# A change to a kernel

A Trainium2 kernel in Tile for eight cores. Each change is traced through the code before it is run; then its result is given, and at the end why.

## The inputs

From the reference program:

~~~python
kernel_name = 'mk_decoder_postln_d1_seqx_r4_565eb8'
~~~

The reference program's inputs, by name, type and shape, before any split over the cores:

~~~text
x: bfloat16 [8, 512, 256]
ctx_1024: bfloat16 [8, 512, 256]
L0_attn_Wq: bfloat16 [256, 256]
L0_attn_bq: bfloat16 [256]
L0_attn_Wk: bfloat16 [256, 64]
L0_attn_bk: bfloat16 [64]
L0_attn_Wv: bfloat16 [256, 64]
L0_attn_bv: bfloat16 [64]
L0_attn_Wo: bfloat16 [256, 256]
L0_attn_bo: bfloat16 [256]
L0_xattn_W_Q: bfloat16 [16, 256, 64]
L0_xattn_W_K: bfloat16 [16, 256, 64]
L0_xattn_W_V: bfloat16 [16, 256, 64]
L0_xattn_W_O: bfloat16 [16, 64, 256]
L0_xattn_b_Q: bfloat16 [16, 64]
L0_xattn_b_K: bfloat16 [16, 64]
L0_xattn_b_V: bfloat16 [16, 64]
L0_xattn_b_O: bfloat16 [256]
L0_ffn_gate_w: bfloat16 [256, 64]
L0_ffn_shared_gate_w: bfloat16 [256, 1]
L0_ffn_shared_gate_up_w: bfloat16 [256, 1024]
L0_ffn_shared_down_w: bfloat16 [512, 256]
L0_ffn_expert_gate_up_w: bfloat16 [64, 256, 256]
L0_ffn_expert_down_w: bfloat16 [64, 128, 256]
~~~

## The kernel

This version passes the check below.

~~~python
import numpy as np
import concourse.bass as bass
from concourse import mybir
BF = mybir.dt.bfloat16
F32 = mybir.dt.float32
I32 = mybir.dt.int32
AF = mybir.ActivationFunctionType
ALU = mybir.AluOpType
AX = mybir.AxisListType.X
GROUPS = [list(range(8))]
MAGIC = 12582912.0
_ALL = ("core_a", "core_b", "hbm")
DUMP = None
def input_shard_spec():
    return {
        "x": (_ALL, None, None),
        "ctx_1024": (_ALL, None, None),
        "L0_ffn_expert_gate_up_w": (_ALL, None, None),
        "L0_ffn_expert_down_w": (_ALL, None, None),
    }
def _constants():
    p = np.arange(128)
    ident = np.eye(128, dtype=np.float32)
    negge = -(p[:, None] >= p[None, :]).astype(np.float32)
    ones = np.ones((128, 128), np.float32)
    reset = np.ones((128, 8, 32), np.float32)
    reset[:, :, 0] = 0
    iolo = np.broadcast_to(np.arange(16)[:, None], (16, 8)).reshape(1, 128)
    iohi = np.broadcast_to(np.arange(8)[:, None], (8, 8)).reshape(1, 64)
    tval = np.broadcast_to(np.arange(32)[:, None], (32, 64)).reshape(1, 2048)
    dmask = (p[:, None] % 8 == np.arange(8)[None, :]).astype(np.float32)
    lomask = (p[:, None] // 8 == np.arange(16)[None, :]).astype(np.float32)
    e128 = np.broadcast_to((128 * np.arange(8))[:, None], (8, 32)).reshape(1, 256)
    own = 128 * np.arange(8)[None, :] + p[:, None] + 128
    pcol = p[:, None].astype(np.float32)
    parts = dict(ident=ident, negge=negge, ones=ones, dmask=dmask, lomask=lomask,
                 iolo=np.broadcast_to(iolo, (128, 128)), iohi=np.broadcast_to(iohi, (128, 64)),
                 tval=np.broadcast_to(tval, (128, 2048)))
    parts32 = dict(reset=reset.reshape(128, 256), e128=np.broadcast_to(e128, (128, 256)), own=own, pcol=pcol,
                   ident=ident)
    return parts, parts32
def kernel(tc, ins, outs):
    nc = tc.nc
    import ml_dtypes
    from contextlib import ExitStack
    V, S, G, T, SY = nc.vector, nc.scalar, nc.gpsimd, nc.tensor, nc.sync
    out = outs[0]
    I = lambda n: ins[n]
    with ExitStack() as es:
        cp = es.enter_context(tc.tile_pool(name="const", bufs=1))
        wk = es.enter_context(tc.tile_pool(name="work", bufs=2))
        att = ExitStack()
        apool = att.enter_context(tc.tile_pool(name="attn", bufs=1))
        cur = {"p": apool}
        keep = {"x2r", "x2b", "x2T", "gw", "sgu", "sdn", "egu", "edn", "zeros", "nhalf", "k16", "k32"}
        pp = att.enter_context(tc.tile_pool(name="probs", bufs=6))
        ps = es.enter_context(tc.tile_pool(name="ps_s", bufs=2, space=bass.MemoryType.PSUM))
        pa = es.enter_context(tc.tile_pool(name="ps_a", bufs=2, space=bass.MemoryType.PSUM))
        pfl = es.enter_context(tc.tile_pool(name="ps_f", bufs=1, space=bass.MemoryType.PSUM))
        pc = es.enter_context(tc.tile_pool(name="ps_c", bufs=1, space=bass.MemoryType.PSUM))
        class _Alternate:
            n = 0
            def tile(self, shape, dt, name):
                self.n += 1
                return (pfl, pc)[self.n % 2].tile(shape, dt, name=name)
        pm = _Alternate()
        dr = es.enter_context(tc.tile_pool(name="dram", bufs=1, space=bass.MemoryType.DRAM))
        def ct(name, shape, dt=BF):
            return (cp if name in keep else cur["p"]).tile(shape, dt, name=name)
        def load(name, shape, src, dt=BF, eng=None):
            t = ct(name, shape, dt)
            (eng or SY).dma_start(out=t[:], in_=src)
            return t
        def dump(name, ap):
            if DUMP is not None:
                DUMP(nc, name, ap)
        c16, c32 = _constants()
        n16 = sum(v.shape[1] for v in c16.values())
        n32 = sum(v.shape[1] for v in c32.values())
        cat16 = np.concatenate([np.asarray(v, np.float32) for v in c16.values()], 1).astype(ml_dtypes.bfloat16)
        cat32 = np.concatenate([np.asarray(v, np.float32) for v in c32.values()], 1).astype(np.float32)
        keep.update({"gw", "zeros"})
        d16 = nc.inline_tensor(cat16, name="cat16")
        d32 = nc.inline_tensor(cat32, name="cat32")
        k16 = ct("k16", [128, n16])
        k32 = ct("k32", [128, n32], F32)
        x_sb = load("x_sb", [128, 4, 256], I("x")[:, :, :].rearrange("o (i p) h -> p (o i) h", p=128))
        S.dma_start(out=k16[:, 0:128], in_=d16[:, 0:128])
        warm = ct("warm", [1, 1], F32)
        V.memset(warm[:], 0.0)
        S.activation(out=warm[:], in_=warm[:], func=AF.Exp)
        wq = load("wq", [128, 2, 256], I("L0_attn_Wq")[:, :].rearrange("(a p) n -> p a n", p=128))
        wkk = load("wkk", [128, 2, 64], I("L0_attn_Wk")[:, :].rearrange("(a p) n -> p a n", p=128), eng=S)
        wv = load("wv", [128, 2, 64], I("L0_attn_Wv")[:, :].rearrange("(a p) n -> p a n", p=128), eng=S)
        K16, o = {}, 0
        for k, v in c16.items():
            K16[k] = k16[:, o:o + v.shape[1]]
            o += v.shape[1]
        K32, o = {}, 0
        for k, v in c32.items():
            K32[k] = k32[:, o:o + v.shape[1]]
            o += v.shape[1]
        ident = K16["ident"]
        br = ct("br", [32, 128])
        G.memset(br[:], 0.0)
        G.dma_start(out=br[0:4, :].rearrange("g (h c) -> g h c", c=32)[:, :, 0:16],
                    in_=I("L0_attn_bq")[:].rearrange("(h g d) -> g h d", h=4, g=4))
        G.dma_start(out=br[4:5, :].rearrange("g (h c) -> g h c", c=32)[:, :, 0:16],
                    in_=I("L0_attn_bk")[:].rearrange("(g h d) -> g h d", g=1, h=4))
        br2 = ct("br2", [32, 128])
        G.memset(br2[:], 0.0)
        wqp = ct("wqp", [128, 2, 4, 4, 32])
        G.memset(wqp[:].bitcast(mybir.dt.uint32), 0)
        wkp = ct("wkp", [128, 2, 4, 32])
        G.memset(wkp[:].bitcast(mybir.dt.uint32), 0)
        bv = load("bv", [128, 64], I("L0_attn_bv")[:].partition_broadcast(128), eng=G)
        kTp = ct("kTp", [128, 4, 512])
        G.memset(kTp[:].bitcast(mybir.dt.uint32), 0)
        KT = ct("KT", [128, 16, 512])
        S.dma_start(out=br2[0:8, :], in_=I("L0_xattn_b_Q")[:, :].rearrange("(a b) e -> a (b e)", b=2))
        S.dma_start(out=br2[8:16, :], in_=I("L0_xattn_b_K")[:, :].rearrange("(a b) e -> a (b e)", b=2))
        c_sb = load("c_sb", [128, 4, 256], I("ctx_1024")[:, :, :].rearrange("o (i p) h -> p (o i) h", p=128))
        bo = load("bo", [128, 256], I("L0_attn_bo")[:].partition_broadcast(128), eng=G)
        WK = ct("WK", [128, 2, 16, 64])
        for a in range(2):
            SY.dma_start(out=WK[:, a], in_=I("L0_xattn_W_K")[:, a * 128:(a + 1) * 128, :].rearrange("h p e -> p h e"))
        wo = load("wo", [128, 2, 256], I("L0_attn_Wo")[:, :].rearrange("(a p) n -> p a n", p=128))
        WV = ct("WV", [128, 2, 16, 64])
        for a in range(2):
            SY.dma_start(out=WV[:, a], in_=I("L0_xattn_W_V")[:, a * 128:(a + 1) * 128, :].rearrange("h p e -> p h e"))
        bV = load("bV", [128, 1024], I("L0_xattn_b_V")[:, :].rearrange("h e -> (h e)").partition_broadcast(128), eng=G)
        WQ = ct("WQ", [128, 2, 16, 64])
        for a in range(2):
            SY.dma_start(out=WQ[:, a], in_=I("L0_xattn_W_Q")[:, a * 128:(a + 1) * 128, :].rearrange("h p e -> p h e"))
        for hf in range(2):
            G.memset(KT[64 - 64 * hf:128 - 64 * hf, :, :].rearrange("p (a b) k -> p a b k", b=2)[:, :, hf, :], 0.0)
        WO = load("WO", [128, 8, 256], I("L0_xattn_W_O")[:, :, :].rearrange("(a b) e d -> (b e) a d", b=2))
        bO = load("bO", [128, 256], I("L0_xattn_b_O")[:].partition_broadcast(128), eng=G)
        gw = ct("gw", [128, 2, 65])
        SY.dma_start(out=gw[:, :, 0:64], in_=I("L0_ffn_gate_w")[:, :].rearrange("(a p) n -> p a n", p=128))
        with nc.allow_non_contiguous_dma(reason="256 elements"):
            SY.dma_start(out=gw[:, :, 64:65], in_=I("L0_ffn_shared_gate_w")[:, :].rearrange("(a p) n -> p a n", p=128))
        sgu = load("sgu", [128, 2, 1024], I("L0_ffn_shared_gate_up_w")[:, :].rearrange("(a p) n -> p a n", p=128))
        sdn = load("sdn", [128, 4, 256], I("L0_ffn_shared_down_w")[:, :].rearrange("(a p) n -> p a n", p=128))
        SY.dma_start(out=k32[:], in_=d32[:, :])
        SY.dma_start(out=k16[:, 128:], in_=d16[:, 128:])
        egu = load("egu", [128, 8, 2, 256], I("L0_ffn_expert_gate_up_w")[:, :, :].rearrange("e (a p) n -> p e a n", p=128))
        edn = load("edn", [128, 8, 256], I("L0_ffn_expert_down_w")[:, :, :].rearrange("e p n -> p e n"))
        ydram = dr.tile([4096, 256], BF, name="ydram")
        xtab = dr.tile([4096, 256], BF, name="xtab")
        zeros = ct("zeros", [128, 2048])
        G.memset(zeros[:].bitcast(mybir.dt.uint32), 0)
        for j in range(4):
            SY.dma_start(out=ydram[:].rearrange("(j p r) h -> j p (r h)", j=4, p=128)[j], in_=zeros[:])
        nhalf = ct("nhalf", [128, 4], F32)
        V.memset(nhalf[:], -0.5)
        def layernorm(src, dsts, name):
            st = wk.tile([128, 6], F32, name=name + "_st")
            V.bn_stats(out=st[:], in_=src)
            mv = wk.tile([128, 2], F32, name=name + "_mv")
            V.bn_aggr(out=mv[:], in_=st[:])
            ve = wk.tile([128, 1], F32, name=name + "_ve")
            V.tensor_scalar(out=ve[:], in0=mv[:, 1:2], scalar1=1e-5, scalar2=None, op0=ALU.add)
            rs = wk.tile([128, 1], F32, name=name + "_rs")
            G.tensor_tensor(out=rs[:], in0=ve[:], in1=nhalf[:, 0:1], op=ALU.pow)
            for d in dsts:
                V.tensor_scalar(out=d, in0=src, scalar1=mv[:, 0:1], scalar2=rs[:], op0=ALU.subtract, op1=ALU.mult)
        xT = ct("xT", [128, 2, 512])
        cT = ct("cT", [128, 2, 512])
        bcols = ct("bcols", [128, 32], F32)
        bcol2 = ct("bcol2", [128, 32], F32)
        qT = ct("qT", [128, 4, 512])
        va = ct("va", [128, 4, 4, 17])
        V.memset(va[:, :, :, 16:17], 1.0)
        xb = ct("xb", [128, 4, 256], F32)
        x1r = ct("x1r", [128, 4, 256], F32)
        x1T = ct("x1T", [128, 2, 512])
        VA = ct("VA", [128, 4, 16, 65])
        V.memset(VA[:, :, :, 64:65], 1.0)
        QT = ct("QT", [128, 8, 512])
        Z2 = ct("Z2", [128, 4, 16, 64])
        x2r = ct("x2r", [128, 4, 256], F32)
        x2b = ct("x2b", [128, 4, 256])
        x2T = ct("x2T", [128, 2, 512])
        rl = ct("rl", [128, 2, 4, 16, 1], F32)
        def transpose_in(src, dst, a, pool, act=False):
            t = pool.tile([128, 512], BF, name="m")
            for i in range(4):
                T.transpose(t[:, i * 128:(i + 1) * 128], src[:, i, a * 128:(a + 1) * 128], ident)
            if act:
                S.activation(out=dst[:, a, :], in_=t[:], func=AF.Copy)
            else:
                V.tensor_copy(out=dst[:, a, :], in_=t[:])
        def bias2():
            t = pc.tile([128, 32], BF, name="m")
            T.transpose(t[:], br2[:], ident[0:32, 0:32])
            V.tensor_copy(out=bcol2[:], in_=t[:])
        def q1proj(g, hf, pool, act=False):
            t = pool.tile([128, 256], F32, name="m")
            for a in range(2):
                T.matmul(t[:], wqp[:, a, g, :, :], xT[:, a, hf * 256:(hf + 1) * 256], start=a == 0, stop=a == 1)
            o = qT[:, g, hf * 256:(hf + 1) * 256]
            if act:
                S.activation(out=o, in_=t[:], func=AF.Identity, bias=bcols[:, g:g + 1])
            else:
                V.tensor_scalar(out=o, in0=t[:], scalar1=bcols[:, g:g + 1], scalar2=None, op0=ALU.add)
        def v1proj():
            t = pc.tile([128, 4, 64], F32, name="m")
            for kb in range(4):
                for a in range(2):
                    T.matmul(t[:, kb, :], xT[:, a, kb * 128:(kb + 1) * 128], wv[:, a, :], start=a == 0, stop=a == 1)
            V.tensor_tensor(out=va[:, :, :, 0:16], in0=t[:].rearrange("p k (h d) -> p k h d", h=4),
                            in1=bv[:].rearrange("p (o h d) -> p o h d", o=1, h=4).to_broadcast([128, 4, 4, 16]), op=ALU.add)
        open_ = {}
        def kproj(hp, a, pool):
            if a == 0:
                open_["k", hp] = pool.tile([128, 512], F32, name="m")
            t = open_["k", hp]
            T.matmul(t[:], WK[:, a, 2 * hp:2 * hp + 2, :], cT[:, a, :], start=a == 0, stop=a == 1)
            if a == 1:
                kt = wk.tile([128, 512], BF, name="kt")
                V.tensor_scalar(out=kt[:], in0=t[:], scalar1=bcol2[:, 8 + hp:9 + hp], scalar2=None, op0=ALU.add)
                for h2 in range(2):
                    r = slice(64 * h2, 64 * h2 + 64)
                    G.tensor_copy(out=KT[r, 2 * hp + h2, :], in_=kt[r, :])
        def vproj(kb, hf, a, pool):
            if a == 0:
                open_["v", kb, hf] = pool.tile([128, 512], F32, name="m")
            t = open_["v", kb, hf]
            T.matmul(t[:], cT[:, a, kb * 128:(kb + 1) * 128], WV[:, a, 8 * hf:8 * hf + 8, :], start=a == 0, stop=a == 1)
            if a == 1:
                V.tensor_tensor(out=VA[:, kb, 8 * hf:8 * hf + 8, 0:64], in0=t[:].rearrange("p (h e) -> p h e", e=64),
                                in1=bV[:, hf * 512:(hf + 1) * 512].rearrange("p (h e) -> p h e", e=64), op=ALU.add)
        def qproj(q0, n, part, half, pool):
            m = 512 // n
            if half == 0:
                open_["q", q0, part] = pool.tile([128, m, n], F32, name="m")
            t = open_["q", q0, part]
            for j in range(half * m // 2, (half + 1) * m // 2):
                hp = part * m + j
                for a in range(2):
                    T.matmul(t[:, j, :], WQ[:, a, 2 * hp:2 * hp + 2, :], x1T[:, a, q0:q0 + n], start=a == 0, stop=a == 1)
            if half == 1:
                V.tensor_tensor(out=QT[:, part * m:part * m + m, q0:q0 + n], in0=t[:],
                                in1=bcol2[:, part * m:part * m + m].rearrange("p (j o) -> p j o", o=1).to_broadcast([128, m, n]), op=ALU.add)
        acc1 = {}
        class Step1:
            lag = 0
            def __init__(self, tiles, g, h0):
                self.tiles, self.g, self.h0 = tiles, g, h0
                self.nq, self.nh = 128 * len(tiles), 2 // len(tiles)
            def scores(self):
                q0 = self.tiles[0] * 128
                st = ps.tile([128, self.nh, 4, self.nq], F32, name="s")
                for h in range(self.nh):
                    for kb in range(4):
                        T.matmul(st[:, h, kb, :], kTp[:, self.h0 + h, kb * 128:(kb + 1) * 128], qT[:, self.g, q0:q0 + self.nq], start=True, stop=True)
                self.p = pp.tile([128, self.nh, 4, self.nq], BF, name="p")
                S.activation(out=self.p[:], in_=st[:], func=AF.Exp, scale=0.25)
            def values(self):
                if self.g == 0 and self.h0 == 0:
                    for i in self.tiles:
                        acc1[i] = pa.tile([128, 272], F32, name="acc")
                for h in range(self.nh):
                    c = (self.g * 4 + self.h0 + h) * 17
                    for n_, i in enumerate(self.tiles):
                        for kb in range(4):
                            T.matmul(acc1[i][:, c:c + 17], self.p[:, h, kb, n_ * 128:(n_ + 1) * 128], va[:, kb, self.h0 + h, :],
                                     start=kb == 0, stop=kb == 3)
        class Step2:
            lag = 1
            def __init__(self, tiles, hp):
                self.tiles, self.hp = tiles, hp
                self.base = tiles[0] * 128
                self.pieces, o = [], 0
                for kb in range(tiles[-1] + 1):
                    q0 = max(0, kb * 128 - self.base)
                    self.pieces.append((kb, q0, 128 * len(tiles) - q0, o))
                    o += 128 * len(tiles) - q0
                self.o = o
            def scores(self):
                st = ps.tile([128, 2, 512], F32, name="s")
                self.p = p = pp.tile([128, 2, 512], BF, name="p")
                for h2 in range(2):
                    for kb, q0, n, c in self.pieces:
                        T.matmul(st[:, h2, c:c + n], KT[:, 2 * self.hp + h2, kb * 128:(kb + 1) * 128],
                                 QT[:, self.hp, self.base + q0:self.base + q0 + n], start=True, stop=True)
                S.activation(out=p[:, :, 0:self.o], in_=st[:, :, 0:self.o], func=AF.Exp, scale=0.125)
                for kb, q0, n, c in self.pieces:
                    d = kb * 128 - self.base
                    if d >= 0:
                        b = c + d - q0
                        G.affine_select(out=p[:, :, b:b + 128], in_=p[:, :, b:b + 128], pattern=[[0, 2], [1, 128]],
                                        compare_op=ALU.is_ge, fill=0.0, base=0, channel_multiplier=-1)
            def values(self):
                nt = len(self.tiles)
                per = 2 // nt
                if self.hp % per == 0:
                    acc1["c"] = pa.tile([128, nt, 2 * per, 65], F32, name="acc")
                acc = acc1["c"]
                for h2 in range(2):
                    hl = (self.hp % per) * 2 + h2
                    for n_, i in enumerate(self.tiles):
                        for kb, q0, n, c in self.pieces[:i + 1]:
                            b = c + n_ * 128 - q0
                            T.matmul(acc[:, n_, hl, :], self.p[:, h2, b:b + 128], VA[:, kb, 2 * self.hp + h2, :], start=kb == 0, stop=kb == i)
                if self.hp % per == per - 1:
                    h0 = 2 * (self.hp - per + 1)
                    t0 = self.tiles[0]
                    r = rl[:, 1, t0:t0 + nt, h0:h0 + 2 * per, :]
                    V.reciprocal(out=r, in_=acc[:, :, :, 64:65])
                    V.tensor_tensor(out=Z2[:, t0:t0 + nt, h0:h0 + 2 * per, :], in0=acc[:, :, :, 0:64],
                                    in1=r.to_broadcast([128, nt, 2 * per, 64]), op=ALU.mult)
        tmp = {}
        def post1a(i):
            a3 = acc1[i][:].rearrange("p (h c) -> p h c", c=17)
            V.reciprocal(out=rl[:, 0, i], in_=a3[:, :, 16:17])
            z = wk.tile([128, 16, 16], BF, name="z1")
            V.tensor_tensor(out=z[:], in0=a3[:, :, 0:16], in1=rl[:, 0, i].to_broadcast([128, 16, 16]), op=ALU.mult)
            zf = z[:].rearrange("p h d -> p (h d)")
            t = pc.tile([128, 2, 128], BF, name="m")
            for a in range(2):
                T.transpose(t[:, a, :], zf[:, a * 128:(a + 1) * 128], ident)
            tmp["zT", i] = wk.tile([128, 2, 128], BF, name="zT1")
            V.tensor_copy(out=tmp["zT", i][:], in_=t[:])
        def post1b(i):
            o_ = pc.tile([128, 256], F32, name="m")
            for a in range(2):
                T.matmul(o_[:], tmp["zT", i][:, a, :], wo[:, a, :], start=a == 0, stop=a == 1)
            pre = wk.tile([128, 256], F32, name="pre")
            V.tensor_tensor(out=pre[:], in0=o_[:], in1=xb[:, i, :], op=ALU.add)
            tmp["x", i] = wk.tile([128, 256], BF, name="x1b")
            layernorm(pre[:], [tmp["x", i][:], x1r[:, i, :]], "ln1")
            G.tensor_tensor(out=x1r[:, i, :], in0=x1r[:, i, :], in1=bO[:], op=ALU.add)
        def post1c(i):
            t = pc.tile([128, 2, 128], BF, name="m")
            for a in range(2):
                T.transpose(t[:, a, :], tmp["x", i][:, a * 128:(a + 1) * 128], ident)
            V.tensor_copy(out=x1T[:, :, i * 128:(i + 1) * 128], in_=t[:])
        def post2a(i):
            zf = Z2[:, i, :, :].rearrange("p h e -> p (h e)")
            t = pc.tile([128, 8, 128], BF, name="m")
            for a in range(8):
                T.transpose(t[:, a, :], zf[:, a * 128:(a + 1) * 128], ident)
            tmp["zT", i] = wk.tile([128, 8, 128], BF, name="zT2")
            V.tensor_copy(out=tmp["zT", i][:], in_=t[:])
        def post2b(i):
            o_ = pc.tile([128, 256], F32, name="m")
            for a in range(8):
                T.matmul(o_[:], tmp["zT", i][:, a, :], WO[:, a, :], start=a == 0, stop=a == 7)
            pre = wk.tile([128, 256], F32, name="pre")
            V.tensor_tensor(out=pre[:], in0=o_[:], in1=x1r[:, i, :], op=ALU.add)
            layernorm(pre[:], [x2b[:, i, :], x2r[:, i, :]], "ln1")
        def post2c(i):
            t = pc.tile([128, 2, 128], BF, name="m")
            for a in range(2):
                T.transpose(t[:, a, :], x2b[:, i, a * 128:(a + 1) * 128], ident)
            V.tensor_copy(out=x2T[:, :, i * 128:(i + 1) * 128], in_=t[:])
        fill = {}
        def at(n, f, *a):
            fill.setdefault(n, []).append((f, a))
        at(0, q1proj, 1, 0, pc)
        at(1, q1proj, 2, 0, pfl)
        at(2, q1proj, 3, 0, pc)
        at(2, transpose_in, c_sb, cT, 0, pfl)
        at(3, transpose_in, c_sb, cT, 1, pc)
        at(3, bias2)
        for g in range(4):
            at(5 + 2 * g, q1proj, g, 1, pc)
        def halves(n, f, *a):
            at(n, f, *a, 0, pfl)
            at(n + 1, f, *a, 1, pfl)
        for i in range(6):
            halves(4 + 2 * i, kproj, i)
        halves(16, vproj, 0, 0)
        halves(18, vproj, 1, 0)
        for i in range(6, 8):
            halves(20 + 2 * i - 12, kproj, i)
        for i in range(4):
            halves(24 + 2 * i, qproj, 0, 256, i)
        halves(32, vproj, 0, 1)
        halves(34, vproj, 1, 1)
        halves(36, qproj, 256, 128, 0)
        halves(38, qproj, 256, 128, 1)
        halves(40, vproj, 2, 0)
        halves(42, qproj, 384, 128, 0)
        halves(44, vproj, 2, 1)
        halves(46, qproj, 384, 128, 1)
        halves(48, vproj, 3, 0)
        halves(50, vproj, 3, 1)
        for i, (a_, b_, c_) in enumerate(((16, 18, 21), (17, 19, 22), (24, 26, 29), (32, 34, 37))):
            at(a_, post1a, i)
            at(b_, post1b, i)
            at(c_, post1c, i)
        for i, (a_, b_, c_) in enumerate(((43, 44, 47), (45, 46, 49), (51, 52, 55))):
            at(a_, post2a, i)
            at(b_, post2b, i)
            at(c_, post2c, i)
        steps = [Step1([0, 1], g, h) for g in range(4) for h in range(4)]
        steps += [Step1([i], g, h) for i in (2, 3) for g in range(4) for h in (0, 2)]
        steps += [Step2(tl, hp) for tl in ([0, 1], [2], [3]) for hp in range(8)]
        with tc.manual_schedule(engines={mybir.EngineType.PE}):
            for a in range(2):
                V.tensor_copy(out=wqp[:, a, :, :, 0:16], in_=wq[:, a, :].rearrange("p (h g d) -> p g h d", h=4, g=4))
            V.tensor_copy(out=wkp[:, :, :, 0:16], in_=wkk[:].rearrange("p a (h d) -> p a h d", h=4))
            t = pa.tile([128, 32], BF, name="acc")
            transpose_in(x_sb, xT, 0, pfl)
            transpose_in(x_sb, xT, 1, pc, True)
            T.transpose(t[:], br[:], ident[0:32, 0:32])
            V.tensor_copy(out=bcols[:], in_=t[:])
            tk = pa.tile([128, 512], F32, name="acc")
            for a in range(2):
                T.matmul(tk[:], wkp[:, a, :, :], xT[:, a, :], start=a == 0, stop=a == 1)
            def kpad(h):
                r = slice(32 * h, 32 * h + 32)
                V.tensor_scalar(out=kTp[r, h, :], in0=tk[r, :], scalar1=bcols[r, 4:5], scalar2=None, op0=ALU.add)
            kpad(0)
            q1proj(0, 0, pfl, True)
            for h in range(1, 4):
                kpad(h)
            steps[0].scores()
            v1proj()
            steps[1].scores()
            for i in range(4):
                G.tensor_tensor(out=xb[:, i, :], in0=x_sb[:, i, :], in1=bo[:], op=ALU.add)
            late = []
            for n, s_ in enumerate(steps):
                if n + 2 < len(steps):
                    steps[n + 2].scores()
                if s_.lag:
                    late.append(s_)
                    if len(late) > 2:
                        late.pop(0).values()
                else:
                    s_.values()
                for f, a in fill.get(n, ()):
                    f(*a)
            for s_ in late:
                s_.values()
            post2a(3)
            post2b(3)
            post2c(3)
        dump("x2", x2r[:])
        att.close()
        cur["p"] = es.enter_context(tc.tile_pool(name="moe", bufs=1, reuse_waits="tile"))
        lg = pa.tile([128, 4, 65], F32, name="acc")
        for i in range(4):
            for a in range(2):
                T.matmul(lg[:, i, :], x2T[:, a, i * 128:(i + 1) * 128], gw[:, a, :], start=a == 0, stop=a == 1)
        m8 = ct("m8", [128, 4, 8], F32)
        for i in range(4):
            V.max(out=m8[:, i, :], in_=lg[:, i, 0:64])
        lm = ct("lm", [128, 4, 64], F32)
        V.tensor_tensor(out=lm[:], in0=lg[:, :, 0:64], in1=m8[:, :, 0:1].to_broadcast([128, 4, 64]), op=ALU.subtract)
        ex = ct("ex", [128, 4, 64], F32)
        S.activation(out=ex[:], in_=lm[:], func=AF.Exp)
        mk = ct("mk", [128, 4, 64], F32)
        V.tensor_tensor(out=mk[:], in0=lg[:, :, 0:64], in1=m8[:, :, 7:8].to_broadcast([128, 4, 64]), op=ALU.is_ge)
        V.tensor_tensor(out=ex[:], in0=ex[:], in1=mk[:], op=ALU.mult)
        sm = ct("sm", [128, 4, 1], F32)
        V.tensor_reduce(out=sm[:], in_=ex[:], axis=AX, op=ALU.add)
        V.reciprocal(out=sm[:], in_=sm[:])
        V.tensor_tensor(out=ex[:], in0=ex[:], in1=sm[:].to_broadcast([128, 4, 64]), op=ALU.mult)
        wen = ct("wen", [128, 4, 64], F32)
        V.scalar_tensor_tensor(out=wen[:], in0=mk[:], scalar=-1.0, in1=ex[:], op0=ALU.add, op1=ALU.add)
        sgl = ct("sgl", [128, 4, 1], F32)
        V.tensor_copy(out=sgl[:], in_=lg[:, :, 64:65])
        wT = ct("wT", [64, 512], F32)
        t = pm.tile([64, 512], F32, name="m")
        for i in range(4):
            T.transpose(t[:, i * 128:(i + 1) * 128], wen[:, i, :], K32["ident"])
        V.tensor_copy(out=wT[:], in_=t[:])
        wr = ct("wr", [8, 8, 512], F32)
        with tc.collective(replica_groups=GROUPS, shared_outs=[wr[:], xtab[:]], sems=2) as cc:
            n1 = cc.remote_dma_broadcast_einops(wr[:], wT[:], remote_sem=cc.sems[0], rearrange="R (S e) t -> S e R t")
            n2 = cc.remote_dma_broadcast_einops(xtab[:].rearrange("(r p i) h -> r p (i h)", r=8, p=128),
                                                x2b[:].rearrange("p i h -> p (i h)"), remote_sem=cc.sems[1], repeat="R p f -> S R p f")
            cc.wait_inc(cc.sems[0], n1, acquire=[wr[:]])
            cc.wait_inc(cc.sems[1], n2, acquire=[xtab[:]])
        act_s = ct("act_s", [128, 4, 512])
        for f in range(4):
            st = ps.tile([128, 2, 512], F32, name="s")
            for u in range(2):
                for a in range(2):
                    T.matmul(st[:, u, :], sgu[:, a, u * 512 + f * 128:u * 512 + (f + 1) * 128], x2T[:, a, :], start=a == 0, stop=a == 1)
            sg = wk.tile([128, 512], F32, name="sg")
            S.activation(out=sg[:], in_=st[:, 0, :], func=AF.Silu)
            V.tensor_tensor(out=act_s[:, f, :], in0=st[:, 1, :], in1=sg[:], op=ALU.mult)
        sgs = ct("sgs", [128, 4, 1], F32)
        S.activation(out=sgs[:], in_=sgl[:], func=AF.Sigmoid)
        base = ct("base", [128, 4, 256], F32)
        for i in range(4):
            t = pm.tile([128, 256], F32, name="m")
            for f in range(4):
                T.matmul(t[:], act_s[:, f, i * 128:(i + 1) * 128], sdn[:, f, :], start=f == 0, stop=f == 3)
            V.scalar_tensor_tensor(out=base[:, i, :], in0=t[:], scalar=sgs[:, i, :], in1=x2r[:, i, :], op0=ALU.mult, op1=ALU.add)
        dump("base", base[:])
        wt = pa.tile([128, 32, 8], F32, name="acc")
        for q in range(32):
            T.transpose(wt[:, q, :], wr[:, q // 4, (q % 4) * 128:(q % 4 + 1) * 128], K32["ident"][0:8, 0:8])
        wb = ct("wb", [128, 32, 8])
        V.tensor_copy(out=wb[:], in_=wt[:])
        mask = ct("mask", [128, 8, 32])
        V.tensor_scalar(out=mask[:], in0=wt[:].rearrange("p q e -> p e q"), scalar1=0.0, scalar2=None, op0=ALU.is_ge)
        mflat = mask[:].rearrange("p e q -> p (e q)")
        cu = pm.tile([128, 2, 256], F32, name="m")
        T.matmul(cu[:, 0, :], K16["ones"], mflat, start=True, stop=True)
        T.matmul(cu[:, 1, :], K16["negge"], mflat, start=True, stop=True)
        sc = ct("sc", [128, 256], F32)
        V.tensor_tensor_scan(out=sc[:], data0=K32["reset"], data1=cu[:, 0, :], initial=0.0, op0=ALU.mult, op1=ALU.add)
        pos = ct("pos", [128, 8, 32], F32)
        pf = pos[:].rearrange("p e q -> p (e q)")
        V.tensor_tensor(out=pf, in0=cu[:, 1, :], in1=sc[:], op=ALU.add)
        V.scalar_tensor_tensor(out=pf, in0=mflat, scalar=-4096.0, in1=pf, op0=ALU.mult, op1=ALU.add)
        V.tensor_scalar(out=pf, in0=pf, scalar1=4096.0, scalar2=None, op0=ALU.add)
        hi = ct("hi", [128, 8, 32], F32)
        hf_ = hi[:].rearrange("p e q -> p (e q)")
        V.tensor_scalar(out=hf_, in0=pf, scalar1=-7.5, scalar2=0.0625, op0=ALU.add, op1=ALU.mult)
        hb = ct("hb", [128, 32, 8])
        V.tensor_scalar(out=hf_, in0=hf_, scalar1=MAGIC, scalar2=MAGIC, op0=ALU.add, op1=ALU.subtract)
        V.tensor_copy(out=hb[:], in_=hi[:].rearrange("p e q -> p q e"))
        lob = ct("lob", [128, 32, 8])
        V.scalar_tensor_tensor(out=lob[:], in0=hi[:].rearrange("p e q -> p q e"), scalar=-16.0,
                               in1=pos[:].rearrange("p e q -> p q e"), op0=ALU.mult, op1=ALU.add)
        key = ct("key", [128, 8, 32], F32)
        kf = key[:].rearrange("p e q -> p (e q)")
        V.tensor_scalar(out=kf, in0=pf, scalar1=128.0, scalar2=8192.0, op0=ALU.is_ge, op1=ALU.mult)
        V.tensor_tensor(out=kf, in0=kf, in1=pf, op=ALU.add)
        V.tensor_tensor(out=kf, in0=kf, in1=K32["e128"], op=ALU.add)
        L = ct("L", [128, 32], F32)
        V.tensor_reduce(out=L[:], in_=key[:].rearrange("p e q -> p q e"), axis=AX, op=ALU.min)
        eh = ct("eh", [128, 32], F32)
        V.tensor_scalar(out=eh[:], in0=L[:], scalar1=-63.5, scalar2=1.0 / 128, op0=ALU.add, op1=ALU.mult)
        V.tensor_scalar(out=eh[:], in0=eh[:], scalar1=MAGIC, scalar2=MAGIC, op0=ALU.add, op1=ALU.subtract)
        chh = ct("chh", [128, 32], F32)
        V.scalar_tensor_tensor(out=chh[:], in0=eh[:], scalar=-128.0, in1=L[:], op0=ALU.mult, op1=ALU.add)
        hv = ct("hv", [128, 2, 32, 8])
        V.tensor_scalar(out=hv[:, 0, :, :], in0=eh[:].rearrange("p (q o) -> p q o", o=1).to_broadcast([128, 32, 8]),
                        scalar1=1.0, scalar2=None, op0=ALU.add)
        V.tensor_copy(out=hv[:, 1, :, :], in_=chh[:].rearrange("p (q o) -> p q o", o=1).to_broadcast([128, 32, 8]))
        ohl = ct("ohl", [128, 32, 16, 8])
        V.tensor_tensor(out=ohl[:], in0=lob[:].rearrange("p q (o e) -> p q o e", o=1).to_broadcast([128, 32, 16, 8]),
                        in1=K16["iolo"].rearrange("p (o l e) -> p o l e", o=1, l=16).to_broadcast([128, 32, 16, 8]), op=ALU.is_equal)
        oh = ct("oh", [128, 32, 8, 8])
        V.tensor_tensor(out=oh[:], in0=hb[:].rearrange("p q (o e) -> p q o e", o=1).to_broadcast([128, 32, 8, 8]),
                        in1=K16["iohi"].rearrange("p (o l e) -> p o l e", o=1, l=8).to_broadcast([128, 32, 8, 8]), op=ALU.is_equal)
        rhs = ct("rhs", [128, 5, 32, 64])
        of = oh[:].rearrange("p q l e -> p (q l e)")
        S.activation(out=rhs[:, 0].rearrange("p q f -> p (q f)"), in_=of, func=AF.Copy, scale=K32["pcol"])
        V.tensor_tensor(out=rhs[:, 1].rearrange("p q f -> p (q f)"), in0=of, in1=K16["tval"], op=ALU.mult)
        for v, src in ((2, wb[:]), (3, hv[:, 0]), (4, hv[:, 1])):
            V.tensor_tensor(out=rhs[:, v].rearrange("p q (l e) -> p q l e", l=8), in0=oh[:],
                            in1=src.rearrange("p q (o e) -> p q o e", o=1).to_broadcast([128, 32, 8, 8]), op=ALU.mult)
        ix = pm.tile([128, 5, 8, 8], F32, name="m")
        for q in range(32):
            T.matmul(ix[:].rearrange("p v l e -> p v (l e)"), ohl[:, q], rhs[:, :, q, :], start=q == 0, stop=q == 31)
        dm = ct("dm", [128, 40, 8], F32)
        V.tensor_tensor(out=dm[:], in0=ix[:].rearrange("p v l e -> p (v l) e"),
                        in1=K16["dmask"].rearrange("p (o e) -> p o e", o=1).to_broadcast([128, 40, 8]), op=ALU.mult)
        red = ct("red", [128, 40, 1], F32)
        V.tensor_reduce(out=red[:], in_=dm[:], axis=AX, op=ALU.add)
        lh2 = ct("lh2", [128, 40, 16])
        V.tensor_tensor(out=lh2[:], in0=red[:].to_broadcast([128, 40, 16]),
                        in1=K16["lomask"].rearrange("p (o l) -> p o l", o=1).to_broadcast([128, 40, 16]), op=ALU.mult)
        mt = pm.tile([128, 5, 8], F32, name="m")
        for v in range(5):
            T.matmul(mt[:, v, :], lh2[:, v * 8:(v + 1) * 8, :], K16["dmask"], start=True, stop=True)
        meta = ct("meta", [128, 5, 8], F32)
        V.tensor_copy(out=meta[:], in_=mt[:])
        dump("meta", meta[:])
        rr = ct("rr", [128, 8], F32)
        V.tensor_scalar(out=rr[:], in0=meta[:, 1, :], scalar1=-1.5, scalar2=0.25, op0=ALU.add, op1=ALU.mult)
        V.tensor_scalar(out=rr[:], in0=rr[:], scalar1=MAGIC, scalar2=MAGIC, op0=ALU.add, op1=ALU.subtract)
        V.scalar_tensor_tensor(out=rr[:], in0=rr[:], scalar=508.0, in1=meta[:, 1, :], op0=ALU.mult, op1=ALU.add)
        V.scalar_tensor_tensor(out=rr[:], in0=meta[:, 0, :], scalar=4.0, in1=rr[:], op0=ALU.mult, op1=ALU.add)
        rowi = ct("rowi", [128, 8], I32)
        V.tensor_copy(out=rowi[:], in_=rr[:])
        hc = ct("hc", [128, 8], F32)
        V.scalar_tensor_tensor(out=hc[:], in0=meta[:, 3, :], scalar=128.0, in1=meta[:, 4, :], op0=ALU.mult, op1=ALU.add)
        ish = ct("ish", [128, 8], F32)
        V.tensor_tensor(out=ish[:], in0=hc[:], in1=K32["own"], op=ALU.is_equal)
        V.scalar_tensor_tensor(out=ish[:], in0=ish[:], scalar=-65536.0, in1=rr[:], op0=ALU.mult, op1=ALU.add)
        V.tensor_scalar(out=ish[:], in0=ish[:], scalar1=65536.0, scalar2=None, op0=ALU.add)
        scat = ct("scat", [128, 8], I32)
        V.tensor_copy(out=scat[:], in_=ish[:])
        dump("rowi", rowi[:])
        dump("scat", scat[:])
        io = ct("io", [128, 1024], mybir.dt.int16)
        G.iota(io[:], pattern=[[1, 1024]], base=128, channel_multiplier=0, allow_small_or_imprecise_dtypes=True)
        cmb = ct("cmb", [128, 8, 1024])
        xs = ct("xs", [128, 8, 256])
        xsT = ct("xsT", [128, 8, 2, 128])
        oe = ct("oe", [128, 8, 256])
        for e in range(8):
            G.indirect_dma_start(out=xs[:, e, :], out_offset=None, in_=xtab[:],
                                 in_offset=bass.IndirectOffsetOnAxis(ap=rowi[:, e:e + 1], axis=0))
        for e in range(8):
            V.tensor_scalar(out=cmb[:, e, 0:128 * (e + 1)], in0=io[:, 0:128 * (e + 1)], scalar1=hc[:, e:e + 1], scalar2=meta[:, 2, e:e + 1],
                            op0=ALU.is_equal, op1=ALU.mult)
        for eg in range(2):
            gps = ps.tile([128, 2, 4, 128], F32, name="s")
            for e4 in range(4):
                e = eg * 4 + e4
                t = pm.tile([128, 2, 128], BF, name="m")
                for a in range(2):
                    T.transpose(t[:, a, :], xs[:, e, a * 128:(a + 1) * 128], ident)
                V.tensor_copy(out=xsT[:, e], in_=t[:])
                for u in range(2):
                    for a in range(2):
                        T.matmul(gps[:, u, e4, :], egu[:, e, a, u * 128:(u + 1) * 128], xsT[:, e, a, :], start=a == 0, stop=a == 1)
            sg = wk.tile([128, 512], F32, name="sg")
            S.activation(out=sg[:], in_=gps[:, 0].rearrange("p e c -> p (e c)"), func=AF.Silu)
            ac = wk.tile([128, 4, 128], BF, name="ac")
            V.tensor_tensor(out=ac[:].rearrange("p e c -> p (e c)"), in0=gps[:, 1].rearrange("p e c -> p (e c)"), in1=sg[:], op=ALU.mult)
            for e4 in range(4):
                e = eg * 4 + e4
                t = pm.tile([128, 256], F32, name="m")
                T.matmul(t[:], ac[:, e4, :], edn[:, e, :], start=True, stop=True)
                S.activation(out=oe[:, e, :], in_=t[:], func=AF.Copy)
        yh = ct("yh", [128, 8, 256])
        scs = []
        for h in range(7, -1, -1):
            t = pa.tile([128, 256], F32, name="acc")
            for e in range(h, 8):
                T.matmul(t[:], cmb[:, e, h * 128:(h + 1) * 128], oe[:, e, :], start=e == h, stop=e == 7)
            V.tensor_copy(out=yh[:, h, :], in_=t[:])
            sc_ = G.indirect_dma_start(out=ydram[:], out_offset=bass.IndirectOffsetOnAxis(ap=scat[:, h:h + 1], axis=0),
                                       in_=yh[:, h, :], in_offset=None, bounds_check=4095, oob_is_err=False)
            for q in scs:
                tc.declare_no_dep(sc_.ins, q.ins, reason="rows are disjoint")
            scs.append(sc_)
        ya = ct("ya", [128, 8, 2, 2, 256])
        yin = ydram[:].rearrange("(s p i) h -> (s p) (i h)", s=8, p=128)
        with tc.collective(replica_groups=GROUPS, shared_outs=[ya[:]], sems=2) as cc:
            ns = []
            for j in range(2):
                ns.append(cc.remote_dma_broadcast_einops(ya[:, :, j].rearrange("p r i h -> p r (i h)"), yin[:, j * 512:(j + 1) * 512],
                                                         remote_sem=cc.sems[j], rearrange="R (S p) f -> S p R f"))
                for q in scs:
                    tc.add_manual_dep(cc.last_trigger.ins, q.ins.name,
                                      mybir.DependencyInfo(mybir.DependencyClass.Sync, mybir.DependencyReason.DATA), reason="scattered rows")
            for j in range(2):
                cc.wait_inc(cc.sems[j], ns[j], acquire=[ya[:, :, j]])
        fin = ct("fin", [128, 2, 2, 256])
        fall = ct("fall", [128, 8, 2, 2, 256])
        fsem = []
        for j in range(2):
            t = pa.tile([128, 512], F32, name="acc")
            for r in range(8):
                T.matmul(t[:], ident, ya[:, r, j].rearrange("p i h -> p (i h)"), start=r == 0, stop=r == 7)
            bj = base[:, 2 * j:2 * j + 2, :]
            V.tensor_tensor(out=bj, in0=t[:].rearrange("p (i h) -> p i h", i=2), in1=bj, op=ALU.add)
            st = wk.tile([128, 2, 6], F32, name="l3s")
            mv = wk.tile([128, 2, 2], F32, name="l3m")
            for i in range(2):
                V.bn_stats(out=st[:, i], in_=bj[:, i, :])
                V.bn_aggr(out=mv[:, i], in_=st[:, i])
            ve = wk.tile([128, 2, 1], F32, name="l3v")
            V.tensor_scalar(out=ve[:], in0=mv[:, :, 1:2], scalar1=1e-5, scalar2=None, op0=ALU.add)
            rs = wk.tile([128, 2, 1], F32, name="l3r")
            G.tensor_tensor(out=rs[:], in0=ve[:], in1=nhalf[:, 0:2].rearrange("p (i o) -> p i o", o=1), op=ALU.pow)
            for i in range(2):
                V.tensor_scalar(out=fin[:, j, i], in0=bj[:, i, :], scalar1=mv[:, i, 0:1], scalar2=rs[:, i], op0=ALU.subtract, op1=ALU.mult)
        with tc.collective(replica_groups=GROUPS, shared_outs=[fall[:]], sems=2) as cc:
            ns = []
            for j in range(2):
                ns.append(cc.remote_dma_broadcast_einops(fall[:, :, j].rearrange("p r i h -> p r (i h)"), fin[:, j].rearrange("p i h -> p (i h)"),
                                                         remote_sem=cc.sems[j], repeat="R p f -> S p R f"))
            for j in range(2):
                cc.wait_inc(cc.sems[j], ns[j], acquire=[fall[:, :, j]])
        for j in range(2):
            for r in range(8):
                (SY if r % 2 else S).dma_start(out=out[r].rearrange("(j i p) h -> j p i h", p=128, i=2)[j], in_=fall[:, r, j])
~~~

## The check

Each version is built for the chip and then run in the instruction-level simulator with its race detector on. The run must end, and the outputs must be finite and agree with the reference within bounds. A version can fail by a data race, a semaphore race, a deadlock, NaN or inf, wrong values, a read of memory that it has not written, or a refusal by the build. The simulator fills memory that was never written with NaN and refuses most reads of bytes that still belong to an earlier tile. Tile gives a tile its slot at its first write; tiles of one tag take their slots in the order in which the code first writes them, while other ready work may be reordered; a deadlock over slots is found when the kernel is built. The race detector takes semaphore waits and drains, with what follows from them, as order. Queue order serves between TensorE's matmuls and transposes, except in the row-tile case below; on another engine it does not order a compute instruction's write after an earlier compute instruction's read, whatever the distance. It also counts as data races, when nothing orders them, two engines on one PSUM bank and 32-partition quadrant, reads included; two matmuls from different row tiles of one tiling mode into one bank and quadrant; and two Pool instructions in which different Q7 cores both read or both write the same 16 partitions, the cores being counted from each operand's start partition. A wait on an engine's compute instruction covers its earlier compute instructions. Most reads of SBUF or PSUM bytes last written under another tensor's name are refused, padding included.

## Change 1, to the kernel above

~~~diff
--- before.py
+++ after.py
@@ -56,14 +56,7 @@
         pp = att.enter_context(tc.tile_pool(name="probs", bufs=6))
         ps = es.enter_context(tc.tile_pool(name="ps_s", bufs=2, space=bass.MemoryType.PSUM))
         pa = es.enter_context(tc.tile_pool(name="ps_a", bufs=2, space=bass.MemoryType.PSUM))
-        pfl = es.enter_context(tc.tile_pool(name="ps_f", bufs=1, space=bass.MemoryType.PSUM))
-        pc = es.enter_context(tc.tile_pool(name="ps_c", bufs=1, space=bass.MemoryType.PSUM))
-        class _Alternate:
-            n = 0
-            def tile(self, shape, dt, name):
-                self.n += 1
-                return (pfl, pc)[self.n % 2].tile(shape, dt, name=name)
-        pm = _Alternate()
+        pm = es.enter_context(tc.tile_pool(name="ps_m", bufs=2, space=bass.MemoryType.PSUM))
         dr = es.enter_context(tc.tile_pool(name="dram", bufs=1, space=bass.MemoryType.DRAM))
         def ct(name, shape, dt=BF):
             return (cp if name in keep else cur["p"]).tile(shape, dt, name=name)
@@ -192,7 +185,7 @@
             else:
                 V.tensor_copy(out=dst[:, a, :], in_=t[:])
         def bias2():
-            t = pc.tile([128, 32], BF, name="m")
+            t = pm.tile([128, 32], BF, name="m")
             T.transpose(t[:], br2[:], ident[0:32, 0:32])
             V.tensor_copy(out=bcol2[:], in_=t[:])
         def q1proj(g, hf, pool, act=False):
@@ -205,7 +198,7 @@
             else:
                 V.tensor_scalar(out=o, in0=t[:], scalar1=bcols[:, g:g + 1], scalar2=None, op0=ALU.add)
         def v1proj():
-            t = pc.tile([128, 4, 64], F32, name="m")
+            t = pm.tile([128, 4, 64], F32, name="m")
             for kb in range(4):
                 for a in range(2):
                     T.matmul(t[:, kb, :], xT[:, a, kb * 128:(kb + 1) * 128], wv[:, a, :], start=a == 0, stop=a == 1)
@@ -318,13 +311,13 @@
             z = wk.tile([128, 16, 16], BF, name="z1")
             V.tensor_tensor(out=z[:], in0=a3[:, :, 0:16], in1=rl[:, 0, i].to_broadcast([128, 16, 16]), op=ALU.mult)
             zf = z[:].rearrange("p h d -> p (h d)")
-            t = pc.tile([128, 2, 128], BF, name="m")
+            t = pm.tile([128, 2, 128], BF, name="m")
             for a in range(2):
                 T.transpose(t[:, a, :], zf[:, a * 128:(a + 1) * 128], ident)
             tmp["zT", i] = wk.tile([128, 2, 128], BF, name="zT1")
             V.tensor_copy(out=tmp["zT", i][:], in_=t[:])
         def post1b(i):
-            o_ = pc.tile([128, 256], F32, name="m")
+            o_ = pm.tile([128, 256], F32, name="m")
             for a in range(2):
                 T.matmul(o_[:], tmp["zT", i][:, a, :], wo[:, a, :], start=a == 0, stop=a == 1)
             pre = wk.tile([128, 256], F32, name="pre")
@@ -333,43 +326,43 @@
             layernorm(pre[:], [tmp["x", i][:], x1r[:, i, :]], "ln1")
             G.tensor_tensor(out=x1r[:, i, :], in0=x1r[:, i, :], in1=bO[:], op=ALU.add)
         def post1c(i):
-            t = pc.tile([128, 2, 128], BF, name="m")
+            t = pm.tile([128, 2, 128], BF, name="m")
             for a in range(2):
                 T.transpose(t[:, a, :], tmp["x", i][:, a * 128:(a + 1) * 128], ident)
             V.tensor_copy(out=x1T[:, :, i * 128:(i + 1) * 128], in_=t[:])
         def post2a(i):
             zf = Z2[:, i, :, :].rearrange("p h e -> p (h e)")
-            t = pc.tile([128, 8, 128], BF, name="m")
+            t = pm.tile([128, 8, 128], BF, name="m")
             for a in range(8):
                 T.transpose(t[:, a, :], zf[:, a * 128:(a + 1) * 128], ident)
             tmp["zT", i] = wk.tile([128, 8, 128], BF, name="zT2")
             V.tensor_copy(out=tmp["zT", i][:], in_=t[:])
         def post2b(i):
-            o_ = pc.tile([128, 256], F32, name="m")
+            o_ = pm.tile([128, 256], F32, name="m")
             for a in range(8):
                 T.matmul(o_[:], tmp["zT", i][:, a, :], WO[:, a, :], start=a == 0, stop=a == 7)
             pre = wk.tile([128, 256], F32, name="pre")
             V.tensor_tensor(out=pre[:], in0=o_[:], in1=x1r[:, i, :], op=ALU.add)
             layernorm(pre[:], [x2b[:, i, :], x2r[:, i, :]], "ln1")
         def post2c(i):
-            t = pc.tile([128, 2, 128], BF, name="m")
+            t = pm.tile([128, 2, 128], BF, name="m")
             for a in range(2):
                 T.transpose(t[:, a, :], x2b[:, i, a * 128:(a + 1) * 128], ident)
             V.tensor_copy(out=x2T[:, :, i * 128:(i + 1) * 128], in_=t[:])
         fill = {}
         def at(n, f, *a):
             fill.setdefault(n, []).append((f, a))
-        at(0, q1proj, 1, 0, pc)
-        at(1, q1proj, 2, 0, pfl)
-        at(2, q1proj, 3, 0, pc)
-        at(2, transpose_in, c_sb, cT, 0, pfl)
-        at(3, transpose_in, c_sb, cT, 1, pc)
+        at(0, q1proj, 1, 0, pm)
+        at(1, q1proj, 2, 0, pm)
+        at(2, q1proj, 3, 0, pm)
+        at(2, transpose_in, c_sb, cT, 0, pm)
+        at(3, transpose_in, c_sb, cT, 1, pm)
         at(3, bias2)
         for g in range(4):
-            at(5 + 2 * g, q1proj, g, 1, pc)
+            at(5 + 2 * g, q1proj, g, 1, pm)
         def halves(n, f, *a):
-            at(n, f, *a, 0, pfl)
-            at(n + 1, f, *a, 1, pfl)
+            at(n, f, *a, 0, pm)
+            at(n + 1, f, *a, 1, pm)
         for i in range(6):
             halves(4 + 2 * i, kproj, i)
         halves(16, vproj, 0, 0)
@@ -378,16 +371,17 @@
             halves(20 + 2 * i - 12, kproj, i)
         for i in range(4):
             halves(24 + 2 * i, qproj, 0, 256, i)
-        halves(32, vproj, 0, 1)
-        halves(34, vproj, 1, 1)
-        halves(36, qproj, 256, 128, 0)
-        halves(38, qproj, 256, 128, 1)
-        halves(40, vproj, 2, 0)
-        halves(42, qproj, 384, 128, 0)
-        halves(44, vproj, 2, 1)
-        halves(46, qproj, 384, 128, 1)
-        halves(48, vproj, 3, 0)
-        halves(50, vproj, 3, 1)
+        halves(32, qproj, 256, 128, 0)
+        halves(34, vproj, 0, 1)
+        at(36, vproj, 1, 1, 0, pm)
+        at(36, vproj, 1, 1, 1, pm)
+        halves(37, qproj, 256, 128, 1)
+        halves(39, vproj, 2, 0)
+        halves(41, qproj, 384, 128, 0)
+        halves(43, vproj, 2, 1)
+        halves(45, vproj, 3, 0)
+        halves(47, qproj, 384, 128, 1)
+        halves(49, vproj, 3, 1)
         for i, (a_, b_, c_) in enumerate(((16, 18, 21), (17, 19, 22), (24, 26, 29), (32, 34, 37))):
             at(a_, post1a, i)
             at(b_, post1b, i)
@@ -404,8 +398,8 @@
                 V.tensor_copy(out=wqp[:, a, :, :, 0:16], in_=wq[:, a, :].rearrange("p (h g d) -> p g h d", h=4, g=4))
             V.tensor_copy(out=wkp[:, :, :, 0:16], in_=wkk[:].rearrange("p a (h d) -> p a h d", h=4))
             t = pa.tile([128, 32], BF, name="acc")
-            transpose_in(x_sb, xT, 0, pfl)
-            transpose_in(x_sb, xT, 1, pc, True)
+            transpose_in(x_sb, xT, 0, pm)
+            transpose_in(x_sb, xT, 1, pm, True)
             T.transpose(t[:], br[:], ident[0:32, 0:32])
             V.tensor_copy(out=bcols[:], in_=t[:])
             tk = pa.tile([128, 512], F32, name="acc")
@@ -415,7 +409,7 @@
                 r = slice(32 * h, 32 * h + 32)
                 V.tensor_scalar(out=kTp[r, h, :], in0=tk[r, :], scalar1=bcols[r, 4:5], scalar2=None, op0=ALU.add)
             kpad(0)
-            q1proj(0, 0, pfl, True)
+            q1proj(0, 0, pm, True)
             for h in range(1, 4):
                 kpad(h)
             steps[0].scores()
~~~

### Trace

1. The diff, hunk by hunk.
   - Pools: `pfl` and `pc` (one bank each) and `_Alternate` go; `pm` becomes a real pool `ps_m`, `bufs=2`, tag "m".
   - `bias2` and `v1proj` take their tile from `pm`.
   - `post1a/b/c` and `post2a/b/c` take theirs from `pm`.
   - The `at(...)` calls and `halves` pass `pm`.
   - The fill table from entry 32 on is reordered: `qproj` 256 part 0 at 32, `vproj(0,1)` at 34, both halves of `vproj(1,1)` at 36, `qproj` 256 part 1 at 37, `vproj(2,0)` at 39, `qproj` 384 part 0 at 41, `vproj(2,1)` at 43, `vproj(3,0)` at 45, `qproj` 384 part 1 at 47, `vproj(3,1)` at 49.
   - The prologue `transpose_in` calls and `q1proj(0, 0, ...)` take `pm`.

2. Names. The uses of `pc` and `pfl` were in `bias2`, `v1proj`, the six post functions, the `at`/`halves` calls and the prologue; each is rewritten. The MoE calls such as `pm.tile([64, 512], F32, name="m")` use arguments that the pool itself accepts, as the other pools are called with `name=`. No stale name remains.

3. PSUM space. `ps` holds [128,2,512] fp32, 4 KiB, two banks, times 2 = 4 banks. `pa` is 2 banks. `pm` tiles reach 2 KiB at most (`[128,512]` fp32, `[128,8,128]` bf16, `cu` [128,2,256] fp32), so 2 banks. The sum is 8 banks, which the Trainium skill's page "PSUM — Partial Sum Buffer" gives as the total.

4. Slots: can PE, in manual order, need a third "m" tile while two are still open? An open tile is one between its half 0 and half 1. Prologue: transposes s0, s1, `q1proj(0,0)` s0, `v1proj` s1, all closed at once. Fill 4: `kproj(0)` half 0 opens. Fill 5: `q1proj(0,1)` was registered first, takes the other slot, then `kproj(0)` half 1 closes. Fills 6 to 11 repeat this; 12 to 15 have no foreign tile.

5. The middle. Fill 16: `vproj(0,0)` half 0, then `post1a(0)` in the other slot; 17: half 1, then `post1a(1)`. Fill 18: `vproj(1,0)` half 0, `post1b(0)`; 19: half 1, `post1b(1)`. 20: `kproj(6)` half 0; 21: half 1, `post1c(0)`; 22: `kproj(7)` half 0, `post1c(1)`; 23: half 1. 24: `qproj` half 0, `post1a(2)`; 26: half 0, `post1b(2)`; 29: half 1, then `post1c(2)`. One foreign tile at most lies inside each open pair.

6. The rearranged end. 32: `qproj` half 0, `post1a(3)`; 33: half 1. 34: `vproj(0,1)` half 0, `post1b(3)`; 35: half 1. 36: `vproj(1,1)` opens and closes. 37: `qproj` half 0, `post1c(3)`; 38: half 1. 39 to 42: no foreign tile. 43: half 0, `post2a(0)`; 44: half 1, `post2b(0)`. 45: half 0, `post2a(1)`; 46: half 1, `post2b(1)`. 47: half 0, `post2c(0)`; 48: half 1. 49: half 0, `post2c(1)`; 50: half 1. Again at most one foreign tile per open pair, so neither strict rotation nor a free-slot choice asks for the open bank. Two pairs never overlap.

7. Could a slot's release need a later PE instruction? Each "m" tile is drained by one Vector or Scalar instruction. Their other needs: `zT1` (2 slots) is written at 16, 17, 24, 32, with readers at 18, 19, 26, 34; the third writer follows its slot's reader. `zT2` is written at 43, 45, 51, read at 44, 46, 52. `x1b` at 18, 19, 26, 34 is read at 21, 22, 29, 37. `kt` is freed by Pool copies. None points forward on PE.

8. Does the reorder read something before it is written? Steps 32–39 are `Step2([0,1])`, 40–47 are `[2]`, 48–55 are `[3]`. Scores of step s are issued at n = s-2 before that entry's fills; values at n = s+2, since `late` pops once it holds more than two.

9. QT. `qproj(256,128,0)` reads x1T columns 256–383, written by `post1c(2)` at 29; it starts at 32. Its output (hp 0–3) is needed by step 40 at n=38; it closes at 33. Part 1 closes at 38, needed by step 44 at n=42. `qproj(384,...)` reads x1T from `post1c(3)` at 37, starts at 41; part 0 closes at 42, needed at n=46. Part 1 closes at 48, needed by step 52 at n=50. All hold.

10. VA. `vproj(0,1)` closes at 35 and `vproj(1,1)` at 36; first use is hp=4, step 36, values at 38. `vproj(2,0)` closes at 40, used by step 40 at 42. `vproj(2,1)` closes at 44, used by step 44 at 46. `vproj(3,0)` closes at 46, used at 50. `vproj(3,1)` closes at 50, used by step 52 at 54. Each producer precedes its reader in program order, so Tile sees a true dependence.

11. Arguments. `at(36, vproj, 1, 1, 0, pm)` gives kb=1, hf=1, a=0, then a=1: start, then stop. `halves(32, qproj, 256, 128, 0)` gives m=4, j 0–1 then 2–3. Both halves of every group still occur, 4 kb by 2 hf for `vproj`, and parts 0 and 1 for 256 and 384.

12. Does sharing a bank create a collision? Two live tiles sit in different banks, and reuse waits for the reader. In `qproj` each j's start/stop pair ends before the next, so a cleared bit harms no open sum; foreign tiles go to the other bank. The K=32 transpose in `bias2` enters a bank only after the prior tile's Vector read, which itself followed that tile's matmuls; no row-tile pair is unordered.

13. MoE. Order is `wT`'s tile, four `base` tiles, `cu`, `ix`, `mt`, then the experts'. Every reader of a tile depends only on earlier tiles; `mt` needs `ix` read first and takes the slot `cu` leaves. No cycle.

14. Weighing. No fault was met. The riskiest new access is the foreign tile placed inside an open pair, for example `post1c(3)` at 37 during `qproj` part 1; it is closed by `pm` having `bufs=2` and by `vproj(1,1)` opening and closing within fill 36. The forecast is a pass.

Verdict before the run: it passes the check (chance of passing: 90 in 100).

### Result

The version passed the check.

## Why change 1 passed

A near version read memory that it had not written, or went out of bounds:

~~~text
concourse.bass_interp.WorkerFailure: Worker process crashed during simulation: 1 (exit code 1), 2 (exit code 1), 3 (exit code 1), 4 (exit code 1), 5 (exit code 1), 6 (exit code 1), 7 (exit code 1), 8 (exit code 1)
Worker 1 raised RuntimeError: Attempt to read data for sbuf tensor VA_204 (id: 45) accessed memory that's partially uninitialized
(The other workers' errors are in this exception's `raised`, and on stderr.)
~~~

From that version to this one:

~~~diff
--- before.py
+++ after.py
@@ -374,12 +374,13 @@
         halves(32, qproj, 256, 128, 0)
         halves(34, vproj, 0, 1)
-        halves(36, vproj, 1, 1)
-        halves(38, qproj, 256, 128, 1)
-        halves(40, qproj, 384, 128, 0)
-        halves(42, vproj, 2, 0)
-        halves(44, vproj, 2, 1)
-        halves(46, qproj, 384, 128, 1)
-        halves(48, vproj, 3, 0)
-        halves(50, vproj, 3, 1)
+        at(36, vproj, 1, 1, 0, pm)
+        at(36, vproj, 1, 1, 1, pm)
+        halves(37, qproj, 256, 128, 1)
+        halves(39, vproj, 2, 0)
+        halves(41, qproj, 384, 128, 0)
+        halves(43, vproj, 2, 1)
+        halves(45, vproj, 3, 0)
+        halves(47, qproj, 384, 128, 1)
+        halves(49, vproj, 3, 1)
         for i, (a_, b_, c_) in enumerate(((16, 18, 21), (17, 19, 22), (24, 26, 29), (32, 34, 37))):
             at(a_, post1a, i)
~~~

The place that could most easily break is the hand-placed order of producers and readers of `VA`. `late` pops once it holds more than two steps, so `values()` of step s runs at entry s+2, ahead of that entry's fills. Step 40, the first of tile `[2]`, reads `VA[:, kb, 2 * self.hp + h2, :]` for kb 0 to 2 at entry 42. `halves(39, vproj, 2, 0)` writes kb=2, heads 0–7, at entry 40, two entries earlier.

In the near version `halves(42, vproj, 2, 0)` finishes at entry 43, so the reads at 42 precede the write in program order and no dependence can put the write first. The message names `VA` as "partially uninitialized", which fits: column 64 holds the memset 1.0, while columns 0–63 are unwritten. It names no block; the printed order leaves only kb=2, heads 0–7, since every other `vproj` there closes before its first read.

The other risk is `bufs=2` in `ps_m`. At most one other "m" tile falls inside an open half 0/half 1 pair, and `vproj(1,1)` opens and closes within entry 36, so PE never needs a third bank.

The deciding rule, read from the code: a producer must come earlier in program order than its reader.

On a chip. No chip run of this version is shown, and a pass in the simulator leaves that open.

The trace in hindsight. The forecast was right. Step 10 decided it: with the two-entry lag of step 8, every `vproj` closes before its first read, including `vproj(2,0)` at 40 against 42. The recount agrees: QT part 0 of 256 closes at 33 for scores at 38, 384 part 0 at 42 for 46, part 1 at 48 for 50; PSUM is 4+2+2=8 banks; each open pair holds at most one foreign tile. Step 14 named the slot order as the riskiest access; the near version shows that the `VA` timing was the tighter place, two entries of margin at 40/42, though step 10 had closed it. The result settles the slot question for the build and the simulator.

To carry over. When filler work is rearranged by hand in a lagged software pipeline, compute the entry at which each producer's last half writes and the entry at which its first reader runs, fills after values; then count the PSUM tiles left open between halves against `bufs`.
